# A change to a kernel

A Trainium2 kernel in raw Bass. Each change is traced through the code before it is run; then its result is given, and at the end why.

## The inputs

From the reference program:

~~~python
kernel_name = 'mk_gnn_preln_d2_gnn_r8_310ea3'
~~~

The reference program's inputs, by name, type and shape:

~~~text
x: float32 [6250, 64]
src: int32 [206250]
dst: int32 [206250]
L0_gnn_W1: float32 [64, 128]
L0_gnn_b1: float32 [128]
L0_gnn_W2: float32 [128, 128]
L0_gnn_b2: float32 [128]
L0_gnn_W3: float32 [128, 128]
L0_gnn_b3: float32 [128]
L0_gnn_W4: float32 [128, 64]
L0_gnn_b4: float32 [64]
L1_gnn_WM1: float32 [64, 128]
L1_gnn_bM1: float32 [128]
L1_gnn_WM2: float32 [128, 128]
L1_gnn_bM2: float32 [128]
L1_gnn_WM3: float32 [128, 64]
L1_gnn_bM3: float32 [64]
L1_gnn_WU1: float32 [128, 128]
L1_gnn_bU1: float32 [128]
L1_gnn_WU2: float32 [128, 128]
L1_gnn_bU2: float32 [128]
L1_gnn_WU3: float32 [128, 64]
L1_gnn_bU3: float32 [64]
~~~

## The kernel

This version passes the check below. Parts that the changes do not touch are left out, as marked.

~~~python
import numpy as np
import concourse.bass as bass
from concourse import mybir
from contextlib import ExitStack
FP32 = mybir.dt.float32
BF16 = mybir.dt.bfloat16
I32 = mybir.dt.int32
I16 = mybir.dt.int16
FP32R = mybir.dt.float32r
FP16 = mybir.dt.float16
U16 = mybir.dt.uint16
U8 = mybir.dt.uint8
# ... lines 13 to 16 left out
P = 128
N = 6250
E = 206250
F = 64
H = 128
# ... lines 22 to 31 stand in the diff
FXP = 3 * FT
TAG = 8192
SMALLEST = 2.0 ** -9
FP16_OF_BF16_ONE = 1.875
GROUP = 32
GROUPS = P // GROUP
HOT_RING = 5
CNT_RING = 3
# ... lines 40 to 42 left out
A_RING = 2
STEP = 4
SPANS = [(0, 2), (2, 6), (6, 10), (10, 14), (14, 18)] + [(w, min(w + 2 * STEP, NW)) for w in range(18, NW, 2 * STEP)]
PIECE = 7
# ... lines 47 to 54 stand in the diff
    def sb(self, name, shape, dt=FP32):
        return self.ctx.enter_context(self.nc.sbuf_tensor(f"{self.tag}_{name}", shape, dt))
    def ps(self, name, shape, dt=FP32):
        return self.ctx.enter_context(self.nc.psum_tensor(f"{self.tag}_{name}", shape, dt))
    def sem(self, name):
        return self.sems.enter_context(self.nc.semaphore(f"{self.tag}_{name}"))
# ... lines 61 to 64 left out
def group_of(u):
    return max(g for g, first in enumerate(FIRST_PAIR) if first <= u)
# ... lines 67 to 71 left out
    if u == 0:
        return range(16 * k, 16 * k + 16)
    return range(20 * k - 12 * (k > SHORT), 20 * k + 20 - 12 * (k >= SHORT))
# ... lines 75 to 84 stand in the diff
    with Phase(nc, "build", sems) as ph:
        sb = ph.sb
        h64 = sums[:, :, 0:F]
        xin = xres[:, :, :]
        parts_pad = sb("parts_pad", [P, NW, FXP], BF16)
        parts66 = parts_pad[:, :, :].rearrange("p w (t f) -> p w t f", f=FT)
        parts64 = parts66[:, :, :, 1:F + 1]
# ... lines 92 to 120 stand in the diff
        tile_no = sb("tile_no", [P, 2 * STEP, RUN], I16)
        scaled = sb("scaled", [P, 2 * STEP, RUN])
        keys_t = sb("keys_t", [P, KEY_RING, 2, P, 2], BF16)
        pairs = [sb(f"cnts{i}", [P, 2, NW, P // 2], U16) for i in range(A_RING)]
# ... lines 125 to 127 left out
        hot_lo = [sb(f"hot_lo{i}", [P, GROUP, P], BF16) for i in range(HOT_RING)]
        hot_a = [sb(f"hot_a{i}", [P, P, NA], FP16) for i in range(2)]
        tmp = pairs[A_RING - 1][:, :, :, :].rearrange("p t w f -> p (t w f)").bitcast(FP32).rearrange("p (w f) -> p w f", f=F)
        ps_cnt = [ph.ps(f"ps_cnt{i}", [P, 2, 512]) for i in range(CNT_RING)]
# ... lines 132 to 151 stand in the diff
        keys_copied = ph.sem("keys_copied")
        hot_ready = ph.sem("hot_ready")
        first_turned = ph.sem("first_keys_turned")
# ... lines 155 to 163 left out
        shares = [slice(NW * i // 4, NW * (i + 1) // 4) for i in range(4)]
        def wide(row, w):
            return stats[:, row, w, None].broadcast_to([P, w.stop - w.start, F])
        def both(u):
            return min(2, NW - 2 * u)
        sevenths = [slice(q * PIECE, (q + 1) * PIECE) for q in range(PIECES)]
        def left_over(q):
            return ps_out[q % 2][:, :, :].rearrange("p t f -> p (t f)")[:, 0:PIECE * F].rearrange("p (w f) -> p w f", f=F)
        with nc.Block() as block:
# ... lines 173 to 179 stand in the diff
                    for i in range(PIECES):
                        sp.dma_start(dram["counts"][i, :, 2 * u:2 * u + both(u), :],
                                     pairs[u % A_RING][:, 0:both(u), i * PIECE:(i + 1) * PIECE, :].bitcast(U8).rearrange("p w c d -> p w (c d)")
                                     ).then_inc(stored[u % A_RING], 16)
                for i in range(A_RING):
                    sp.wait_ge(stored[i], 16 * PIECES * len(range(i, NU, A_RING)))
# ... lines 186 to 230 stand in the diff
                done = [0]
                def link(ins):
# ... lines 233 to 268 stand in the diff
                    dve.wait_ge(edges_in[g], 16 * n)
                    src, dst = edges[:, lo:hi, :, 0], edges[:, lo:hi, :, 1]
                    link(v.tensor_scalar(tile_no[:, 0:n, :], src, 7, None, ALU.logical_shift_right))
                    v.scalar_tensor_tensor(keys[:, 0, lo:hi, :], tile_no[:, 0:n, :], float(-P), src, ALU.mult, ALU.add)
                    link(v.scalar_tensor_tensor(scaled[:, 0:n, :], dst, 64.0, tile_no[:, 0:n, :], ALU.mult, ALU.add))
                    v.tensor_tensor(keys[:, 1, lo:hi, :], scaled[:, 0:n, :],
                                    node64[:, lo:hi, None].broadcast_to([P, n, RUN]), ALU.subtract).then_inc(keyed, 1)
                def match(hot, grid, k, width, u, c, n):
                    shape = [P, n, width // 2, 2]
                    return v.tensor_tensor(hot.rearrange("p c (k t) -> p c k t", t=2),
                                           grid[:, :].rearrange("p (k t) -> p k t", t=2)[:, None, :, :].broadcast_to(shape),
                                           keys_t[:, u % KEY_RING, k, c:c + n, None, :].broadcast_to(shape), ALU.is_equal)
                def chunk_hots(u, c, n):
                    if c == 0:
                        dve.wait_ge(keys_copied, u + 1)
                        if u >= 2:
                            dve.wait_ge(counted, base(u - 1))
                    match(hot_a[u % 2][:, c:c + n, :], grid_a, 1, NA, u, c, n)
                def lane_hots(u, q):
                    s = u * GROUPS + q
                    if s >= HOT_RING:
                        dve.wait_ge(counted, counted_with(s - HOT_RING))
                    match(hot_lo[s % HOT_RING][:, :, :], grid_lo, 0, P, u, GROUP * q, GROUP).then_inc(hot_ready, 1)
                def total_pair(u):
                    n = both(u)
                    dve.wait_ge(summed_out, 2 * u + n)
                    v.tensor_reduce(sums[:, 2 * u:2 * u + n, :],
                                    ps_out[u % 2][:, 0:n, 0:3 * FX].rearrange("p w (t f) -> p w f t", t=3), AX.X,
                                    ALU.add).then_inc(totalled, 1)
                def norm_total(q):
                    v.tensor_reduce(stats[:, 0, shares[q]], xin[:, shares[q], :], AX.X, ALU.add).then_inc(summed, 1)
                def norm_mean(q):
                    dve.wait_ge(summed, q + 1)
                    v.tensor_scalar(stats[:, 1, shares[q]], stats[:, 0, shares[q]], 1.0 / F, None, ALU.mult).then_inc(averaged, 1)
                def norm_centre(q):
                    dve.wait_ge(averaged, q + 1)
                    v.tensor_tensor(h64[:, shares[q], :], xin[:, shares[q], :], wide(1, shares[q]),
                                    ALU.subtract).then_inc(centred, 1)
                def norm_squares(q):
                    dve.wait_ge(squared, q + 1)
                    v.tensor_reduce(stats[:, 2, shares[q]], tmp[:, shares[q], :], AX.X, ALU.add).then_inc(squares_summed, 1)
                def norm_invert():
                    dve.wait_ge(rooted, 1)
                    link(v.reciprocal(stats[:, 4, :], stats[:, 3, :]))
                def norm_scale(q):
# ... lines 314 to 345 stand in the diff
                for u in range(1, NU):
                    if u > 1:
                        chunk_hots(u, 0, P)
                    for q in range(GROUPS):
                        if u == 1:
                            chunk_hots(u, GROUP * q, GROUP)
                        lane_hots(u, q)
                        if q == 0 and u >= 3:
                            total_pair(u - 3)
# ... lines 355 to 362 stand in the diff
                v.tensor_copy(seen_sums[:, 0:NW:2, :], sums[:, 0:NW:2, 0:1])
                link(v.tensor_copy(seen_sums[:, 1:NW:2, :], sums[:, 1:NW:2, F:FX]))
            @block.scalar
            def _(act):
                def copy_keys(u, b):
# ... lines 368 to 370 left out
                    nc.scalar.activation(keys_t[:, u % KEY_RING, :, :, :], ps_key[b % CNT_RING][:, :, :, None].broadcast_to([P, 2, P, 2]),
                                         ACT.Identity).then_inc(keys_copied, 1)
                def copy_counts(u, k):
# ... lines 374 to 379 left out
                    act.wait_ge(counted, b + 1)
                    n = both(u)
                    d = nodes_of(u, k)
# ... lines 383 to 396 stand in the diff
                                         ACT.Identity).then_inc(keys_copied, 1)
                def copy_first(lo, hi):
                    for k in range(lo, hi):
# ... lines 400 to 403 left out
                def round1(q):
                    act.wait_ge(rest, q + 1)
                    nc.scalar.activation(parts64[:, sevenths[q], 1, 0:F], left_over(q), ACT.Identity).then_inc(part1, 1)
# ... lines 407 to 420 stand in the diff
                round0(0)
                round0(1)
                round0(2)
                round1(0)
# ... lines 425 to 431 stand in the diff
                round1(2)
                round0(5)
                round1(3)
                round2(2)
                round2(3)
                round0(6)
# ... lines 438 to 444 stand in the diff
                round2(5)
                round1(6)
                round2(6)
                copy_first(6, steps(0))
                for u in range(1, NU):
                    for k in range(steps(u)):
# ... lines 451 to 460 stand in the diff
                    pe.wait_ge(keyed, group_of(u) + 1)
                    for k in range(2):
                        last = nc.tensor.transpose(to[:, k, :], keys[:, k, 2 * u:2 * u + 2, :].rearrange("p w e -> p (w e)"),
                                                   ident_b[:, :])
                    return last
                def count(u, k):
                    b = base(u) + k
                    d = nodes_of(u, k)
                    if b >= CNT_RING:
                        pe.wait_ge(copied, b - CNT_RING + 1)
                    if b in (2, 6):
                        pe.wait_ge(keys_copied, 1 if b == 2 else 3)
                    if k == SHORT and 0 < u < NU - 2:
                        turn_keys(u + 2, ps_key[b % CNT_RING])
                    for odd in range(2):
                        kind = (BF16, FP16)[odd]
                        for j, c in enumerate(d[odd::2]):
# ... lines 478 to 480 left out
                            for t in range(both(u)):
                                e = slice(t * RUN, (t + 1) * RUN)
                                last = nc.tensor.matmul(ps_cnt[b % CNT_RING][:, t, j * NW:(j + 1) * NW],
# ... lines 484 to 486 left out
                    last.then_inc(counted, 1)
                def use(u, lo, hi):
                    for t in range(lo, hi):
                        w, c = 2 * u + t // (NW + 1), t % (NW + 1)
                        to = ps_out[u % 2][:, w % 2, 0:3 * FX].rearrange("p (t f) -> p t f", f=FX)
                        with_check = slice(w % 2, w % 2 + FX)
# ... lines 493 to 499 left out
                        if c < NW:
                            last = nc.tensor.matmul(to, cnts[u % A_RING][:, w % 2, c, :],
                                                    parts66[:, c, :, with_check], start=(c == 0), stop=False)
                        else:
                            last = nc.tensor.matmul(to, small_b[:, :], parts66[:, w, :, with_check],
# ... lines 505 to 519 stand in the diff
                        pe.wait_ge(part2, q - 1)
                    nc.tensor.matmul(left_over(q), ident[:, :], h64[:, sevenths[q], :], start=True, stop=False)
                    nc.tensor.matmul(left_over(q), minus_b[:, :], parts64[:, sevenths[q], 0, 0:F], start=False, stop=True).then_inc(rest, 1)
                def take_second(q):
                    pe.wait_ge(part1, q + 1)
                    nc.tensor.matmul(left_over(q), minus_b[:, :], parts64[:, sevenths[q], 1, 0:F], start=False, stop=True,
                                     skip_group_check=True).then_inc(rest2, 1)
                def count_first(lo, hi):
                    for k in range(lo, hi):
# ... lines 529 to 567 left out
WIDE_RING = 3
# ... lines 569 to 577 left out
def place(step, b):
# ... lines 579 to 582 left out
    if b == BLOCKS - 1:
        first = {"w3": 0, "w4": 1, "tx": 2, "th": 5, "m1": 7, "m2": 8, "m3": 9, "ty": 10}
    elif b == BLOCKS - 2:
        first = {"w3": 1, "w4": 2, "tx": 3, "th": 8, "m1": 10, "m2": 11, "m3": 12, "ty": 13}
    else:
        first = {"w3": 1, "w4": 2, "tx": 3, "th": 6, "m1": 8, "m2": 9, "m3": 10, "ty": 13}
# ... lines 589 to 598 left out
def net(nc, sems, dram, xres, sums, hT, keys, seen_sums, ident, W, Bc, left, out):
    with Phase(nc, "net", sems) as ph:
        sb = ph.sb
        first = sb("first", [P, NW, 2 * H], FP32R)
# ... lines 603 to 621 left out
        ones = sb("ones", [P, P])
        node = sb("node", [P, NW])
# ... lines 624 to 679 left out
        def half(b):
# ... lines 681 to 695 left out
        def store(sp, b):
            w = windows(b)
            sp.wait_ge(r_ready, b + 1)
            sp.dma_start(out[:, w.start * F:w.stop * F].rearrange("p (w f) -> p w f", f=F), xres[:, w, :]).then_inc(stored, 16)
        with nc.Block() as block:
            @block.sync
            def _(sp):
                for e in range(2 * BLOCKS * PIECES):
                    if e >= RAW_RING:
                        engine, n = EXPAND[e - RAW_RING]
                        sp.wait_ge(grown[engine], n)
# ... lines 707 to 715 left out
                sp.wait_ge(stored, 16 * BLOCKS)
            @block.gpsimd
            def _(pool):
# ... lines 719 to 721 left out
                def link(ins):
                    done[0] += 1
                    ins.then_inc(pool_steps, 1)
                    pool.wait_ge(pool_steps, done[0])
                def add_own(b):
                    for e in pieces(0)[b * PIECES:(b + 1) * PIECES]:
# ... lines 728 to 731 left out
                        for j, k in own_tiles(e):
                            tile = expanded[e % WIDE_RING][:, j, k, :]
                            last = nc.gpsimd.tensor_tensor(tile, tile, ident[:, :], ALU.add)
# ... lines 735 to 760 left out
            def _(dve):
# ... lines 762 to 823 left out
                def scale(b):
# ... lines 825 to 829 left out
                def take_h1(b):
                    rows, cols = lanes(b)
# ... lines 832 to 839 left out
                    for t in range(rows // F):
                        last = v.tensor_tensor(h1_parts[F:P, t * cols:(t + 1) * cols], ps_m[t * F:(t + 1) * F, 0:cols],
                                               h1_high[t * F:(t + 1) * F, 0:cols].bitcast(FP32), ALU.subtract)
                    last.then_inc(h1_lower, 1)
                    for t in range(rows // F):
                        to = slice(columns(b).start + t * cols, columns(b).start + (t + 1) * cols)
                        last = v.tensor_copy(hT[0:F, to], ps_m[t * F:(t + 1) * F, 0:cols])
# ... lines 847 to 863 left out
                def take_u3(b):
                    rows, cols = lanes(b)
# ... lines 866 to 1024 left out
            def _(pe):
# ... lines 1026 to 1081 left out
                def use2(e):
# ... lines 1083 to 1092 left out
                    for k in range(PIECE):
                        c = i * PIECE + k
                        last = nc.tensor.matmul(ps_z[b % 4][:, 0:n * P], second[:, c, :], expanded[e % WIDE_RING][:, 0:n, k, :],
# ... lines 1096 to 1099 left out
                def narrow_layer(weights, x, b):
                    rows, cols = lanes(b)
                    for t in range(rows // F):
                        last = mm(ps_ft[t * F:(t + 1) * F, 0:cols], weights, x[:, t * cols:(t + 1) * cols])
                    return last
                def turn_back(x, b):
                    rows, cols = lanes(b)
                    for j in range(cols // P):
                        last = nc.tensor.transpose(ps_check[:, j * rows:(j + 1) * rows], x[0:rows, j * P:(j + 1) * P], ident[0:rows, 0:rows])
                    return last
                def first_layers(p):
                    for b in at("m1", p):
# ... lines 1112 to 1117 left out
                        for k in range(2):
                            last = nc.tensor.matmul(ps_t[:, 0:size(b) * P], wm[k][:, :], h1_parts[:, 0:size(b) * P], start=(k == 0), stop=(k == 1))
# ... lines 1120 to 1153 left out
                    for b in at("th", p):
                        rows, cols = lanes(b)
                        pe.wait_ge(n_done, b + 1)
                        pe.wait_ge(relu3, earlier("w3", "th", b))
                        for j in range(cols // P):
                            last = nc.tensor.transpose(ps_m[0:rows, j * P:(j + 1) * P], h1[:, j * rows:(j + 1) * rows], ident[:, :])
# ... lines 1160 to 1194 left out
def general(nc, sems, a, ident, W, Bc, left, out):
    with Phase(nc, "any", sems) as ph:
        sb = ph.sb
# ... lines 1198 to 1207 left out
        ramp = sb("ramp", [P, P])
# ... lines 1209 to 1219 left out
        ps_out = [ph.ps(f"ps_out{i}", [P, 3 * H]) for i in range(2)]
# ... lines 1221 to 1223 left out
        consts, x_in, x_out = ph.sem("consts"), ph.sem("x_in"), ph.sem("x_out")
# ... lines 1225 to 1243 left out
        with nc.Block() as block:
            @block.gpsimd
            def _(pool):
                with pool.If(flag(pool) > 0):
                    kw = dict(allow_small_or_imprecise_dtypes=True)
# ... lines 1249 to 1266 left out
            def _(dve):
                v = nc.vector
                done = [0]
                def link(ins):
                    done[0] += 1
                    ins.then_inc(links, 1)
                    dve.wait_ge(links, done[0])
# ... lines 1274 to 1289 left out
                def begin(k):
                    p, width, acc, with_self = sums[k]
                    for w in range(NW):
                        if with_self:
                            link(v.tensor_tensor(total[:, 0:width], p[:, w, 2, :], p[:, w, 1, :], ALU.add))
                            v.tensor_tensor(acc[:, w, :], total[:, 0:width], p[:, w, 0, :], ALU.add).then_inc(added[k], 1)
# ... lines 1296 to 1299 left out
                def add_columns(k):
                    p, width, acc, with_self = sums[k]
                    with dve.Fori(0, NCH) as i:
                        dve.wait_ge(column_in[k], i * 32 + 32)
                        v.tensor_copy(column_f[:, :], column[:, 1:2]).then_inc(steps, 1)
                        v.tensor_tensor(src_hot[:, :, :], pairs[:, None, :, 0].broadcast_to([P, NW, P]),
                                        lane[:, :, None].broadcast_to([P, NW, P]), ALU.is_equal).then_inc(hot_ready, 1)
                        dve.wait_ge(steps, i * 2 + (2 * k * NCH + 1))
                        v.tensor_scalar(local[:, :], base[:, :], column_f[:, 0:1], -1.0, ALU.subtract, ALU.mult).then_inc(steps, 1)
                        dve.wait_ge(steps, i * 2 + (2 * k * NCH + 2))
                        v.tensor_tensor(dst_hot[:, :, :], ramp[:, None, :].broadcast_to([P, NW, P]),
                                        local[:, :, None].broadcast_to([P, NW, P]), ALU.is_equal).then_inc(hot_ready, 1)
                        for w in range(NW):
                            dve.wait_ge(scattered[k], i * NW + (w + 1))
                            v.tensor_reduce(total[:, 0:width],
                                            ps_out[w % 2][:, 0:3 * width].rearrange("p (t f) -> p f t", f=width), AX.X,
                                            ALU.add).then_inc(totalled[k], 1)
                            dve.wait_ge(totalled[k], i * NW + (w + 1))
                            v.tensor_tensor(acc[:, w, :], acc[:, w, :], total[:, 0:width], ALU.add).then_inc(added[k], 1)
                            dve.wait_ge(added[k], i * NW + (NW + w + 1))
                def network(k):
                    h, width, hidden, last, wide = nets[k]
# ... lines 1322 to 1335 left out
                with dve.If(flag(dve) > 0):
                    v.memset(eps[:, :], 1e-5)
                    dve.wait_ge(consts, 3)
                    dve.wait_ge(x_in, 16)
# ... lines 1340 to 1355 left out
            def _(act):
                def root(k):
                    act.wait_ge(summed, k + 1)
                    nc.scalar.activation(stats[:, 3, :], stats[:, 2, :], ACT.Sqrt, bias=eps[:, 0:1], scale=1.0 / F).then_inc(rooted, 1)
                def take(k):
                    width = sums[k][1]
                    with act.Fori(0, NCH) as i:
                        act.wait_ge(gathered, i + (k * NCH + 1))
                        nc.scalar.activation(message[:, 0:3 * width], ps_message[:, 0:3 * width], ACT.Identity).then_inc(taken, 1)
                def network(k):
                    hidden = nets[k][2]
                    for w in range(NW):
                        for m, (weight, bias) in enumerate(hidden):
                            act.wait_ge(product, hidden_before(k) + w * len(hidden) + m + 1)
                            nc.scalar.activation(hid[m][:, :], ps_h[:, :], ACT.Relu, bias=Bc[bias][:, 0:1]).then_inc(relued, 1)
# ... lines 1371 to 1381 left out
            def _(pe):
                def add_columns(k):
                    p, width, acc, with_self = sums[k]
                    with pe.Fori(0, NCH) as i:
                        pe.wait_ge(hot_ready, i * 2 + (2 * k * NCH + 2))
                        for c in range(NW):
                            last = nc.tensor.matmul(parted(ps_message[:, 0:3 * width], width), src_hot[:, c, :], p[:, c, :, :],
                                                    start=(c == 0), stop=(c == NW - 1))
                        last.then_inc(gathered, 1)
                        pe.wait_ge(taken, i + (k * NCH + 1))
# ... lines 1392 to 1395 left out
                def network(k):
                    h, width, hidden, last, wide = nets[k]
                    pe.wait_ge(mlp_ready, k + 1)
                    for w in range(NW):
# ... lines 1400 to 1408 left out
                        nc.tensor.matmul(ps_f[:, 0:wide], x_now, W[last][:, :], start=True, stop=True).then_inc(last_out, 1)
# ... lines 1410 to 1417 left out
_INS = ["x", "src", "dst",
# ... lines 1419 to 1421 left out
def gnn(nc, a, out):
    with ExitStack() as ctx:
        def sb(name, shape, dt=FP32):
            return ctx.enter_context(nc.sbuf_tensor(name, shape, dt))
# ... lines 1426 to 1434 left out
        ROWS = ("L0_gnn_b4", "L1_gnn_bM3", "L1_gnn_bU3")
# ... lines 1436 to 1453 left out
        with nc.sbuf_tensor("eye_ramp", [P, P], FP32) as ramp, nc.sbuf_tensor("eye_lane", [P, 1], FP32) as lane, nc.Block() as block:
            @block.gpsimd
            def _(pool):
                kw = dict(allow_small_or_imprecise_dtypes=True)
                nc.gpsimd.iota(ramp[:, :], [[1, P]], 0, 0, **kw).then_inc(idx, 1)
                nc.gpsimd.iota(lane[:, :], [[0, 1]], 0, 1, **kw).then_inc(idx, 1)
            @block.vector
            def _(dve):
                dve.wait_ge(idx, 2)
                nc.vector.tensor_scalar(ident[:, :], ramp[:, :], lane[:, 0:1], None, ALU.is_equal).then_inc(idx, 1)
                dve.wait_ge(idx, 3)
        def load_rest(sp):
# ... lines 1466 to 1468 left out
            for name in _INS[3:]:
                if name in W:
                    if name in TWICE:
                        for half in range(2):
                            sp.dma_start(W[name + "_twice"][half * F:(half + 1) * F, :], a[name]).then_inc(loaded, 16)
                    else:
                        sp.dma_start(W[name][:, :], a[name]).then_inc(loaded, 16)
                elif name in ROWS:
                    sp.dma_start(Bc[name][:, :], row(name)).then_inc(loaded, 16)
                    for half in range(2):
                        sp.dma_start(Bc[name + "_twice"][half * F:(half + 1) * F, :], a[name].rearrange("(f o) -> f o", o=1)).then_inc(loaded, 16)
                else:
                    sp.dma_start(Bc[name][:, :], a[name].rearrange("(f o) -> f o", o=1)).then_inc(loaded, 16)
            sp.dma_start(Bc["L0_gnn_b2r"][:, :], row("L0_gnn_b2")).then_inc(loaded, 16)
            sp.wait_ge(loaded, 16 * loads)
# ... lines 1484 to 1486 left out
def kernel(**inputs):
    import concourse.bacc as bacc
    from concourse.bass_utils import run_bass_kernel_spmd
    nc = bacc.Bacc("TRN2", target_bir_lowering=False, num_devices=1)
    arrays = {f"in_{name}": np.ascontiguousarray(inputs[name]) for name in _INS[3:]}
# ... lines 1492 to 1500 stand in the diff
    for name, arr in arrays.items():
        aps[name[3:]] = nc.dram_tensor(name, arr.shape, mybir.dt.from_np(arr.dtype), kind="ExternalInput").ap()
# ... lines 1503 to 1505 left out
    r = run_bass_kernel_spmd(nc, [arrays], core_ids=[0])
    return np.ascontiguousarray(r.results[0]["out"].reshape(P, NW, F).transpose(1, 0, 2).reshape(NW * P, F)[0:N])
~~~

## The check

Each version is built for the chip and then run in the instruction-level simulator with its race detector on. The run must end, and the outputs must be finite and agree with the reference within bounds. A version can fail by a data race, a semaphore race, a deadlock, NaN or inf, wrong values, a read of memory that it has not written, or a refusal by the build. The simulator fills memory that was never written with NaN and refuses most reads of bytes that still belong to an earlier tile.

## Change 1, to the kernel above

~~~diff
--- before.py
+++ after.py
@@ -22,10 +22,12 @@
 NW = -(-N // P)
 NCH = -(-E // P)
 EP = (NCH + 1) * P
-NPIV = -(-NCH // P)
 FAR = 64 * P
 RUN = 64
 NU = -(-NW // 2)
+ROWS = 64
+LOOK = 3
+LOOKS = -(-NU // LOOK)
 NA = NW + NW % 2
 FX = F + 1
 FT = F + 2
@@ -47,8 +49,7 @@
 PIECES = NW // PIECE
 BLOCKS = -(-NW // 4)
 FIRST_PAIR = [lo // 2 for lo, hi in SPANS]
-ROWS_BEHIND = {2: (4,), 3: (5,), 5: (6, 7), 6: (8,)}
-assert 4 * 512 <= NW * (P - FX) and NW <= 49 and 2 * P * NU < FAR and NW % PIECE == 0
+assert 4 * 512 <= NW * (P - FX) and NW <= 49 and 2 * P * NU < FAR and NW % PIECE == 0 and E % N == 0
 class Phase:
     def __init__(self, nc, tag, sems):
         self.nc, self.tag, self.ctx, self.sems = nc, tag, ExitStack(), sems
@@ -75,10 +76,14 @@
 def counted_with(s):
     u, q = divmod(s, GROUPS)
     return base(u) + 1 + max(k for k in range(steps(u)) if nodes_of(u, k).start < GROUP * (q + 1))
-def compare_step(g):
-    return {4: (1, 2), 5: (3, 0)}.get(g, (FIRST_PAIR[g] - 6 - 2 * (g - 6), 0))
-def starts_at(g):
-    return {3: (1, 1), 4: (2, 1), 5: (4, 1)}.get(g, (FIRST_PAIR[g] - 5 - 2 * (g - 6), 1))
+def span_of(w):
+    return w * (E // N) - (ROWS - E // N) // 2
+def first_row(w):
+    return min(max(span_of(w), 0), NCH - ROWS)
+def look(k):
+    return slice(LOOK * k, min(LOOK * k + LOOK, NU))
+def found_with(w):
+    return w // 2 // LOOK
 def keys_at(g):
     return FIRST_PAIR[g] - 2, 0
 def build(nc, sems, dram, a, xres, sums, keys, seen_sums, ident, load_rest):
@@ -92,29 +97,20 @@
         ramp = sb("ramp", [P, P])
         part = sb("part", [P, 1])
         node64 = sb("node64", [P, NW])
-        node = sb("node", [P, NW])
-        node_half = sb("node_half", [P, NW])
         grid_lo = sb("grid_lo", [P, P], BF16)
         grid_a = sb("grid_a", [P, NA], BF16)
-        ones = sb("ones", [P, P])
-        tri = sb("tri", [P, P])
         ident_b = sb("ident_b", [P, P], BF16)
         minus_b = sb("minus_b", [P, P], BF16)
         small_b = sb("small_b", [P, P], BF16)
-        piv = sb("piv", [P, NPIV], I16)
-        piv_bits = sb("piv_bits", [P, 2, NPIV], I16)
-        piv_key = sb("piv_key", [P, 2, NPIV])
-        piv_lo = sb("piv_lo", [P, NPIV, P], BF16)
-        piv_hi = sb("piv_hi", [P, NPIV, NW], BF16)
-        hist = sb("hist", [P, NW])
-        hist_sum = sb("hist_sum", [P, NW])
-        ones_w = sb("ones_w", [P, NW])
-        row_f = sb("row_f", [P, NW])
-        row128 = sb("row128", [P, NW])
-        row_i = sb("row_i", [P, NW], I32)
-        rows = sb("rows", [P, NW, P], I16)
-        below = piv_lo[:, 0:2 * STEP, :]
-        below_n = sb("below_n", [P, NW])
+        piv = sb("piv", [P, NU], I16)
+        pair_node = sb("pair_node", [P, NU])
+        piv_off = sb("piv_off", [P, NU, 2], BF16)
+        span_base = sb("span_base", [P, NW])
+        lane_share = sb("lane_share", [P, P], BF16)
+        half = sb("half", [P, 1])
+        minus_half = sb("minus_half", [P, 1], BF16)
+        row_step = sb("row_step", [P, 1], BF16)
+        sign = sb("sign", [P, 2, NU, P], BF16)
         start_i = sb("start_i", [P, NW], I32)
         edges = sb("edges", [P, NW, RUN, 2], I16)
         tag_parts = sb("tag_parts", [P, 2, NW])
@@ -132,20 +128,21 @@
         ps_out = [ph.ps(f"ps_out{i}", [P, 2, 256]) for i in range(2)]
         ps_key = [bank[:, :, :].bitcast(BF16)[:, :, 1024 - P:1024] for bank in ps_cnt]
         first_keys = [ps_key[2], ps_key[0], ps_cnt[0][:, :, :].bitcast(BF16)[:, :, 1024 - 2 * P:1024 - P]]
-        ps_hist, ps_row = ps_out[1][:, 0, 0:NW], ps_out[1][:, 0, 64:64 + NW]
+        ps_start = ps_out[1][:, 1, 256 - NW:256]
+        span_rows, span_before = [hot_lo[1 + i][:, 0:NU, :].bitcast(I16) for i in range(2)]
+        past, jump = [hot_a[1][:, :, :].bitcast(BF16).rearrange("p c a -> p (c a)")[:, i * NU * P:(i + 1) * NU * P]
+                      .rearrange("p (u e) -> p u e", e=P) for i in range(2)]
         consts = ph.sem("constants_ready")
         tags = ph.sem("tag_columns")
         links = ph.sem("vector_steps")
         piv_in = ph.sem("pivots_loaded")
         x_in = ph.sem("x_loaded")
-        piv_hot = ph.sem("pivot_one_hots")
-        hist_out = ph.sem("histogram_out")
-        hist_ready = ph.sem("histogram_ready")
-        ranked = ph.sem("pivots_ranked")
-        rows_known = ph.sem("rows_known")
-        rows_in = [ph.sem(f"rows_in{g}") for g in range(len(SPANS))]
-        compared = ph.sem("rows_compared")
-        halves_ready = ph.sem("halves_ready")
+        span_in = [ph.sem(f"span_in{i}") for i in range(2)]
+        passed = ph.sem("pivots_passed")
+        jumps = ph.sem("row_jumps")
+        selected = ph.sem("rows_selected")
+        signed = ph.sem("rows_signed")
+        ranked = ph.sem("starts_ranked")
         starts_known = ph.sem("starts_known")
         edges_in = [ph.sem(f"edges_in{g}") for g in range(len(SPANS))]
         keyed = ph.sem("keyed")
@@ -173,7 +170,9 @@
             @block.sync
             def _(sp):
                 sp.dma_start(piv[:, :], a["piv"]).then_inc(piv_in, 16)
-                sp.dma_start(xin, a["x"].rearrange("p (w f) -> p w f", f=F)).then_inc(x_in, 16)
+                for i, u in enumerate((slice(0, LOOK), slice(LOOK, NU))):
+                    sp.dma_start(span_rows[:, u, :], a["rows"].rearrange("p (u e) -> p u e", e=P)[:, u, :]).then_inc(span_in[i], 16)
+                    sp.dma_start(span_before[:, u, :], a["rows_before"].rearrange("p (u e) -> p u e", e=P)[:, u, :]).then_inc(span_in[i], 16)
                 load_rest(sp)
                 for u in range(NU):
                     sp.wait_ge(copied, base(u + 1))
@@ -186,45 +185,44 @@
             @block.gpsimd
             def _(pool):
                 kw = dict(allow_small_or_imprecise_dtypes=True)
+                for t in range(2):
+                    nc.gpsimd.iota(pair_node[t * ROWS:(t + 1) * ROWS, :], [[2 * P, NU]], t * P, 0, **kw).then_inc(consts, 1)
+                pool.wait_ge(consts, 2)
+                nc.gpsimd.iota(grid_lo[:, :], [[1, P]], 0, 0, **kw).then_inc(consts, 1)
                 nc.gpsimd.iota(ramp[:, :], [[1, P]], 0, 0, **kw).then_inc(consts, 1)
                 nc.gpsimd.iota(part[:, :], [[0, 1]], 0, 1, **kw).then_inc(consts, 1)
-                nc.gpsimd.memset(ones[:, :], 1.0).then_inc(consts, 1)
-                nc.gpsimd.memset(ones_w[:, :], 1.0).then_inc(consts, 1)
-                nc.gpsimd.iota(node[:, :], [[P, NW]], 0, 1, **kw).then_inc(consts, 1)
+                nc.gpsimd.memset(lane_share[:, :], -1.0 / P).then_inc(consts, 1)
+                nc.gpsimd.memset(half[:, :], 0.5).then_inc(consts, 1)
+                nc.gpsimd.memset(minus_half[:, :], -0.5).then_inc(consts, 1)
+                nc.gpsimd.memset(row_step[:, :], float(P)).then_inc(consts, 1)
+                inner = [w for w in range(NW) if first_row(w) == span_of(w)]
+                nc.gpsimd.iota(span_base[:, inner[0]:inner[-1] + 1], [[P * (E // N), len(inner)]], P * span_of(inner[0]) - P // 2, 0, **kw
+                               ).then_inc(consts, 1)
+                for lo, hi in ((0, inner[0]), (inner[-1] + 1, NW)):
+                    for w in range(lo, hi):
+                        last = nc.gpsimd.memset(span_base[:, w:w + 1], float(P * first_row(w) - P // 2))
+                    last.then_inc(consts, 1)
                 nc.gpsimd.iota(node64[:, :], [[64 * P, NW]], 0, 64, **kw).then_inc(consts, 1)
-                nc.gpsimd.iota(grid_lo[:, :], [[1, P]], 0, 0, **kw).then_inc(consts, 1)
                 nc.gpsimd.iota(grid_a[:, :], [[1, NA]], 0, 0, **kw).then_inc(consts, 1)
                 nc.gpsimd.memset(keys[:, :, NW:2 * NU, :], -1.0).then_inc(consts, 1)
                 nc.gpsimd.iota(tag_parts[:, 0, :], [[0, NW]], 0, 1, **kw).then_inc(tags, 1)
                 nc.gpsimd.iota(tag_parts[:, 1, :], [[P, NW]], TAG, 0, **kw).then_inc(tags, 1)
                 nc.gpsimd.memset(parts66[:, :, 2, 0:FT:F + 1], 0.0).then_inc(tags, 1)
-                def gather_rows(g, lo, hi):
+                def gather_edges(g, lo, hi):
                     for w in range(lo, hi):
-                        nc.gpsimd.indirect_dma_start(rows[:, w, :], None, a["dst_rows"],
-                                                     bass.IndirectOffsetOnAxis(ap=row_i[:, w:w + 1], axis=0)
-                                                     ).then_inc(rows_in[g], 16)
-                def gather_edges(g, lo, hi):
-                    pool.wait_ge(starts_known, g + 1)
-                    for w in range(lo, hi):
+                        if w == lo or found_with(w) != found_with(w - 1):
+                            pool.wait_ge(starts_known, found_with(w) + 1)
                         nc.gpsimd.indirect_dma_start(edges[:, w, :, :].rearrange("p e k -> p (e k)"), None, a["edges"],
                                                      bass.IndirectOffsetOnAxis(ap=start_i[:, w:w + 1], axis=0)
                                                      ).then_inc(edges_in[g], 16)
-                pool.wait_ge(rows_known, 1)
-                gather_rows(0, *SPANS[0])
-                gather_rows(1, SPANS[1][0], SPANS[1][1] - 1)
-                gather_edges(0, *SPANS[0])
-                gather_rows(1, SPANS[1][1] - 1, SPANS[1][1])
-                gather_rows(2, *SPANS[2])
-                gather_edges(1, *SPANS[1])
-                gather_rows(3, *SPANS[3])
+                for g in range(0, 3):
+                    gather_edges(g, *SPANS[g])
                 pool.wait_ge(tags, 3)
                 for t in range(2):
                     nc.gpsimd.tensor_scalar(parts66[:, :, t, 0:FT:F + 1], tag_parts[:, t, :, None].broadcast_to([P, NW, 2]), 1 / SMALLEST,
                                             None, ALU.mult).then_inc(tags, 1)
-                for g in range(2, len(SPANS)):
+                for g in range(3, len(SPANS)):
                     gather_edges(g, *SPANS[g])
-                    for later in ROWS_BEHIND.get(g, ()):
-                        gather_rows(later, *SPANS[later])
             @block.vector
             def _(dve):
                 v = nc.vector
@@ -233,36 +231,18 @@
                     done[0] += 1
                     ins.then_inc(links, 1)
                     dve.wait_ge(links, done[0])
-                def find_pivots():
-                    dve.wait_ge(consts, 3)
-                    v.tensor_scalar(tri[:, :], ramp[:, :], part[:, 0:1], None, ALU.is_gt)
-                    v.tensor_scalar(ident_b[:, :], ramp[:, :], part[:, 0:1], None, ALU.is_equal)
-                    v.tensor_scalar(minus_b[:, :], ramp[:, :], part[:, 0:1], -1.0, ALU.is_equal, ALU.mult)
-                    v.tensor_scalar(small_b[:, :], ramp[:, :], part[:, 0:1], SMALLEST, ALU.is_equal, ALU.mult)
-                    dve.wait_ge(piv_in, 16)
-                    v.tensor_scalar(piv_bits[:, 0, :], piv[:, :], 127, None, ALU.bitwise_and)
-                    link(v.tensor_scalar(piv_bits[:, 1, :], piv[:, :], 7, None, ALU.logical_shift_right))
-                    link(v.tensor_copy(piv_key[:, :, :], piv_bits[:, :, :]))
-                    v.tensor_tensor(piv_lo[:, :, :], ramp[:, None, :].broadcast_to([P, NPIV, P]),
-                                    piv_key[:, 0, :, None].broadcast_to([P, NPIV, P]), ALU.is_equal)
-                    v.tensor_tensor(piv_hi[:, :, :], ramp[:, None, 0:NW].broadcast_to([P, NPIV, NW]),
-                                    piv_key[:, 1, :, None].broadcast_to([P, NPIV, NW]), ALU.is_equal).then_inc(piv_hot, 1)
-                def sum_pivots():
-                    dve.wait_ge(hist_out, 1)
-                    link(v.tensor_copy(hist[:, :], ps_hist))
-                    dve.wait_ge(consts, 9)
-                    v.tensor_scalar(node_half[:, :], node[:, :], -0.5, None, ALU.add).then_inc(halves_ready, 1)
-                    link(v.tensor_tensor_scan(hist_sum[:, :], ones_w[:, :], hist[:, :], 0.0, ALU.mult, ALU.add))
-                    v.tensor_tensor(hist_sum[:, :], hist_sum[:, :], hist[:, :], ALU.subtract).then_inc(hist_ready, 1)
-                def find_rows():
-                    dve.wait_ge(ranked, 1)
-                    link(v.tensor_scalar(row_f[:, :], ps_row, -1.0, 0.0, ALU.add, ALU.max))
-                    v.tensor_scalar(row128[:, :], row_f[:, :], float(P), float(P // 2), ALU.mult, ALU.add)
-                    v.tensor_copy(row_i[:, :], row_f[:, :]).then_inc(rows_known, 1)
-                def find_starts(g):
-                    lo, hi = SPANS[g]
-                    dve.wait_ge(compared, hi)
-                    v.scalar_tensor_tensor(start_i[:, lo:hi], below_n[:, lo:hi], 0.5, row128[:, lo:hi], ALU.mult, ALU.add).then_inc(starts_known, 1)
+                def pass_pivots(u):
+                    shape = [P, u.stop - u.start, P // 2, 2]
+                    v.tensor_tensor(past[:, u, :].rearrange("p u (k t) -> p u k t", t=2),
+                                    grid_lo[:, :].rearrange("p (k t) -> p k t", t=2)[:, None, :, :].broadcast_to(shape),
+                                    piv_off[:, u, None, :].broadcast_to(shape), ALU.is_gt).then_inc(passed, 1)
+                def row_jumps(i, u):
+                    dve.wait_ge(span_in[i], 32)
+                    v.tensor_tensor(jump[:, u, :], span_rows[:, u, :], span_before[:, u, :], ALU.subtract).then_inc(jumps, 1)
+                def find_starts(k):
+                    lo, hi = 2 * look(k).start, min(2 * look(k).stop, NW)
+                    dve.wait_ge(ranked, k + 1)
+                    v.tensor_tensor(start_i[:, lo:hi], ps_start[:, lo:hi], span_base[:, lo:hi], ALU.add).then_inc(starts_known, 1)
                 def find_keys(g):
                     lo, hi = SPANS[g]
                     n = hi - lo
@@ -314,32 +294,42 @@
                     v.scalar_tensor_tensor(h64[:, sevenths[q], :], h64[:, sevenths[q], :], 0.0, wide(4, sevenths[q]), ALU.max,
                                            ALU.mult).then_inc(normalized, 1)
                 v.memset(eps[:, :], 1e-5 * SMALLEST ** 2)
-                find_pivots()
-                sum_pivots()
-                find_rows()
+                dve.wait_ge(consts, 5)
+                v.tensor_scalar(ident_b[:, :], ramp[:, :], part[:, 0:1], None, ALU.is_equal)
+                v.tensor_scalar(minus_b[:, :], ramp[:, :], part[:, 0:1], -1.0, ALU.is_equal, ALU.mult)
+                dve.wait_ge(piv_in, 16)
+                link(v.tensor_tensor(piv_off[:, :, :], piv[:, :, None].broadcast_to([P, NU, 2]),
+                                     pair_node[:, :, None].broadcast_to([P, NU, 2]), ALU.subtract))
+                pass_pivots(look(0))
+                row_jumps(0, look(0))
+                pass_pivots(slice(LOOK, NU))
+                v.tensor_scalar(small_b[:, :], ramp[:, :], part[:, 0:1], SMALLEST, ALU.is_equal, ALU.mult)
+                dve.wait_ge(consts, 15)
+                find_starts(0)
+                row_jumps(1, slice(LOOK, NU))
                 dve.wait_ge(x_in, 16)
                 for q in range(4):
                     norm_total(q)
+                    if 0 < q < 3:
+                        find_starts(q)
+                find_keys(0)
                 for q in range(4):
                     norm_mean(q)
                 for q in range(4):
                     norm_centre(q)
-                    if q == 1:
-                        find_starts(0)
+                chunk_hots(0, 0, GROUP)
+                lane_hots(0, 0)
                 for q in range(4):
                     norm_squares(q)
-                find_keys(0)
-                chunk_hots(0, 0, GROUP)
-                lane_hots(0, 0)
-                find_starts(1)
+                chunk_hots(0, GROUP, GROUP)
+                for k in range(3, LOOKS):
+                    find_starts(k)
+                lane_hots(0, 1)
                 norm_invert()
                 for q in range(PIECES):
                     norm_scale(q)
-                chunk_hots(0, GROUP, GROUP)
-                lane_hots(0, 1)
                 chunk_hots(0, 2 * GROUP, GROUP)
                 lane_hots(0, 2)
-                find_starts(2)
                 find_keys(1)
                 chunk_hots(0, 3 * GROUP, GROUP)
                 lane_hots(0, 3)
@@ -355,8 +345,6 @@
                         for g in range(2, len(SPANS)):
                             if (u, q) == keys_at(g):
                                 find_keys(g)
-                            if g >= 3 and (u, q) == starts_at(g):
-                                find_starts(g)
                 for u in range(NU - 3, NU):
                     total_pair(u)
                 dve.wait_ge(totalled, NU)
@@ -383,14 +371,12 @@
                     nc.scalar.activation(pairs[u % A_RING][:, 0:n, :, d.start // 2:d.stop // 2],
                                          ps_cnt[b % CNT_RING][:, 0:n, 0:len(d) // 2 * NW].rearrange("p t (n a) -> p t a n", a=NW),
                                          ACT.Copy, bias=0.01, scale=256 / FP16_OF_BF16_ONE).then_inc(copied, 1)
-                def compare_rows(g, first=0, stop=2 * STEP):
-                    lo, hi = SPANS[g]
-                    act.wait_ge(rows_in[g], 16 * (hi - lo))
-                    if g:
-                        act.wait_ge(compared, lo)
-                    for w in range(lo + first, min(lo + stop, hi)):
-                        nc.scalar.activation(below[:, w - lo, :], rows[:, w, :], ACT.Sign, bias=node_half[:, w:w + 1], scale=-1.0,
-                                             accum_out=below_n[:, w:w + 1]).then_inc(compared, 1)
+                def sign_rows(k):
+                    u = look(k)
+                    n, turns = u.stop - u.start, min(2, NW - 2 * u.start)
+                    act.wait_ge(selected, k + 1)
+                    nc.scalar.activation(sign[:, 0:turns, u, :], ps_cnt[k % CNT_RING][:, 0:turns, 0:n * P].rearrange("p t (u e) -> p t u e", e=P),
+                                         ACT.Sign, bias=half[:, 0:1]).then_inc(signed, 1)
                 def copy_first_keys(u):
                     act.wait_ge(first_turned, 1 + (u > 0))
                     nc.scalar.activation(keys_t[:, u, :, :, :], first_keys[u][:, :, :, None].broadcast_to([P, 2, P, 2]),
@@ -407,14 +393,16 @@
                 def round2(q):
                     act.wait_ge(rest2, q + 1)
                     nc.scalar.activation(parts64[:, sevenths[q], 2, 0:F], left_over(q), ACT.Identity).then_inc(part2, 1)
-                act.wait_ge(halves_ready, 1)
-                nc.scalar.activation(scaled[:, 0, 0:1], node_half[:, 0:1], ACT.Sign)
-                compare_rows(0)
+                act.dma_start(xin, a["x"].rearrange("p (w f) -> p w f", f=F)).then_inc(x_in, 16)
+                act.wait_ge(consts, 7)
+                for k in range(0, 3):
+                    sign_rows(k)
+                copy_first_keys(0)
                 for q, w in enumerate(shares):
                     act.wait_ge(centred, q + 1)
                     nc.scalar.activation(tmp[:, w, :], h64[:, w, :], ACT.Square).then_inc(squared, 1)
-                copy_first_keys(0)
-                compare_rows(1)
+                for k in range(3, LOOKS):
+                    sign_rows(k)
                 act.wait_ge(squares_summed, 4)
                 nc.scalar.activation(stats[:, 3, :], stats[:, 2, :], ACT.Sqrt, bias=eps[:, 0:1], scale=SMALLEST ** 2 / F).then_inc(rooted, 1)
                 copy_first(0, 2)
@@ -425,7 +413,6 @@
                 round0(3)
                 round1(1)
                 round2(0)
-                compare_rows(2)
                 round2(1)
                 round0(4)
                 copy_first(2, 4)
@@ -438,7 +425,6 @@
                 copy_first_keys(1)
                 copy_first_keys(2)
                 round1(4)
-                compare_rows(3)
                 copy_first(4, 6)
                 round1(5)
                 round2(4)
@@ -451,10 +437,6 @@
                         if k == SHORT and 0 < u < NU - 2:
                             copy_keys(u + 2, base(u) + k)
                         copy_counts(u, k)
-                        for g in range(4, len(SPANS)):
-                            pair, at = compare_step(g)
-                            if u == pair and 0 <= k - at < STEP:
-                                compare_rows(g, 2 * (k - at), 2 * (k - at) + 2)
             @block.tensor
             def _(pe):
                 def turn_keys(u, to):
@@ -505,15 +487,43 @@
                                                     start=False, stop=True)
                         if c == NW:
                             last.then_inc(summed_out, 1)
-                pe.wait_ge(piv_hot, 1)
-                for j in range(NPIV):
-                    last = nc.tensor.matmul(ps_hist, piv_lo[:, j, :], piv_hi[:, j, :], start=(j == 0), stop=(j == NPIV - 1))
-                last.then_inc(hist_out, 1)
-                pe.wait_ge(hist_ready, 1)
-                nc.tensor.matmul(ps_row, tri[:, :], hist[:, :], start=True, stop=False)
-                nc.tensor.matmul(ps_row, ones[:, :], hist_sum[:, :], start=False, stop=True).then_inc(ranked, 1)
+                def select_rows(k):
+                    u = look(k)
+                    n = u.stop - u.start
+                    if k >= CNT_RING:
+                        pe.wait_ge(signed, k - CNT_RING + 1)
+                    pe.wait_ge(passed, 1 + (k > 0))
+                    turns = min(2, NW - 2 * u.start)
+                    for t in range(turns):
+                        nc.tensor.matmul(ps_cnt[k % CNT_RING][:, t, 0:n * P].rearrange("p (u e) -> p u e", e=P), lane_share[:, :],
+                                         grid_lo[:, None, :].broadcast_to([P, n, P]), start=True, stop=False)
+                    pe.wait_ge(jumps, 1 + (k > 0))
+                    for j in range(n):
+                        for t in range(turns):
+                            e = slice(t * ROWS, (t + 1) * ROWS)
+                            last = nc.tensor.matmul(ps_cnt[k % CNT_RING][:, t, j * P:(j + 1) * P], jump[e, u.start + j, :],
+                                                    past[e, u.start + j, :], start=False, stop=(j == n - 1))
+                    last.then_inc(selected, 1)
+                def rank_rows(k):
+                    pe.wait_ge(signed, k + 1)
+                    for w in range(2 * look(k).start, min(2 * look(k).stop, NW)):
+                        u, t = divmod(w, 2)
+                        e = slice(t * ROWS, (t + 1) * ROWS)
+                        nc.tensor.matmul(ps_start[:, w:w + 1], sign[:, t, u, :], minus_half[:, :], start=True, stop=False)
+                        last = nc.tensor.matmul(ps_start[:, w:w + 1], past[e, u, :], row_step[e, :], start=False, stop=True)
+                    last.then_inc(ranked, 1)
                 pe.wait_ge(consts, 9)
+                for k in range(0, 3):
+                    select_rows(k)
+                for k in range(0, 3):
+                    rank_rows(k)
+                pe.wait_ge(consts, 15)
                 turn_keys(0, first_keys[0]).then_inc(first_turned, 1)
+                for first in range(3, LOOKS, 3):
+                    for k in range(first, first + 3):
+                        select_rows(k)
+                    for k in range(first, first + 3):
+                        rank_rows(k)
                 def take_first(q):
                     pe.wait_ge(part0, q + 1)
                     if q >= 2:
@@ -1492,9 +1502,15 @@
     src = np.pad(np.asarray(inputs["src"]), (0, EP - E)).astype(np.int16)
     dst = np.pad(np.asarray(inputs["dst"]), (0, EP - E), constant_values=FAR).astype(np.int16)
     arrays["in_edges"] = np.ascontiguousarray(np.stack([src, dst], axis=-1))
-    arrays["in_dst_rows"] = np.ascontiguousarray(dst.reshape(NCH + 1, P))
-    pivots = np.pad(dst.reshape(NCH + 1, P)[0:NCH, 0], (0, NPIV * P - NCH), constant_values=FAR)
-    arrays["in_piv"] = np.ascontiguousarray(pivots.reshape(NPIV, P).T)
+    rows = dst.reshape(NCH + 1, P)
+    spans = np.array([[first_row(min(2 * u + t, NW - 1)) for u in range(NU)] for t in range(2)])
+    at = spans[:, None, :] + np.arange(ROWS)[None, :, None]
+    pivots, before = rows[at, 0], rows[at - 1]
+    pivots[:, 0, :] = -1
+    before[:, 0, :, :] = P * (2 * np.arange(NU)[None, :, None] + np.arange(2)[:, None, None])
+    arrays["in_piv"] = np.ascontiguousarray(pivots.reshape(P, NU))
+    arrays["in_rows"] = np.ascontiguousarray(rows[at].reshape(P, NU * P))
+    arrays["in_rows_before"] = np.ascontiguousarray(before.reshape(P, NU * P))
     x = np.pad(np.asarray(inputs["x"]), ((0, NW * P - N), (0, 0)))
     arrays["in_x"] = np.ascontiguousarray(x.reshape(NW, P, F).transpose(1, 0, 2).reshape(P, NW * F))
     aps = {}
~~~

### Trace

1. Hunks in order.
- Constants: `NPIV` goes; `ROWS=64`, `LOOK=3`, `LOOKS` come. With NW=49 and NU=25, LOOKS=9. E/N=33 and NCH=1612. `ROWS_BEHIND` goes and the assert gains `E % N == 0`.
- Helpers: `span_of`, `first_row`, `look`, `found_with` replace `compare_step` and `starts_at`.
- SBUF: the histogram buffers and `rows` go; `pair_node`, `piv_off`, `span_base`, `lane_share`, `half`, `minus_half`, `row_step`, `sign` come.
- Views and semaphores: `ps_start` in `ps_out[1]`, `span_rows/span_before` in `hot_lo[1..2]`, `past/jump` in `hot_a[1]`; semaphores `span_in`, `passed`, `jumps`, `selected`, `signed`, `ranked`.
- Sync: span loads replace the x load, which moves to the scalar queue.
- GpSimd: new constants; the row gathers go.
- Vector: `pass_pivots`, `row_jumps`, new `find_starts`, new program order.
- Scalar: `sign_rows` replaces `compare_rows`.
- Tensor: `select_rows` and `rank_rows` replace the histogram matmuls.
- Host: two new arrays, and `in_piv` refilled.

2. Do the `consts` counts match? The increments are pair_node 2, grid_lo 3, ramp 4, part 5, lane_share 6, half 7, minus_half 8, row_step 9, span_base iota 10, its two edge memsets 11 and 12 (inner is w=1..47, because `span_of(0)=-15` is clamped to 0 and `span_of(48)=1569` to 1548), node64 13, grid_a 14, keys 15. The waits are Vector 5 and 15, Scalar 7, Tensor 9 and 15. Each lies at or above the last constant its readers need, and 15 is reached. The Pool stream waits only on its own `consts` 2 before these, so it does not depend on another engine here.

3. Host shapes. `spans` is (2,25), `at` is (2,64,25), `rows[at,0]` reshapes to (128,25), and `rows[at]` to (128,3200). `at-1` is -1 for window 0 row 0, and `before[:, 0]` overwrites that entry. The largest `at` is 1548+63=1611, inside the 1613 rows. The global `ROWS=64` is shadowed only inside `gnn`, whose own `ROWS` is a local tuple; `build` reads the global.

4. Is the arithmetic right? The forced pivot -1 makes the first window row always past. Jumps over past rows telescope to `dst - P*w`. The first matmul adds 128·(-1/128)·j = -j. Sign with bias 0.5 gives +1 for dst >= node and -1 below. `rank_rows` gives -sum/2 + 128·count, and `span_base = P*first - 64` completes P·(first+count-1) + below. Ordinary offsets stay under 256, exact in bf16; the FAR jump near 1943 may round, but its sign survives. The values agree.

5. Space and views. `past` and `jump` take 2·3200 = 6400 two-byte elements; `hot_a[1]` holds 128·50 = 6400, an exact fit. `hot_lo[i]` has 32 rows and 25 are used. `select_rows` writes at most 384 fp32 columns, in one bank per t. `ps_start` is columns 463..511 of its bank, clear of `left_over`'s 0..447. `sign` adds 12800 bytes per partition, while the removed `rows` alone gave 12544 and `piv_lo` 3328, so SBUF does not grow from this pair. The new operands use SBUF inputs and PSUM outputs for Tensor, and no PSUM on GpSimd.

6. Vector's opening by hand. After `consts` 5 and `piv_in` 16 it builds `piv_off`. `pass_pivots(look(0))` makes `passed`=1. `row_jumps(0, look(0))` waits `span_in[0]` 32 (two DMAs of 16) and makes `jumps`=1. `pass_pivots(slice(LOOK, NU))` makes `passed`=2. Then come `small_b`, `dve.wait_ge(consts, 15)`, `find_starts(0)`, and only afterwards `row_jumps(1, slice(LOOK, NU))`. `find_starts(0)` begins with `dve.wait_ge(ranked, k + 1)`, that is `ranked` >= 1.

7. Tensor's opening by hand. After `consts` 9:
- `select_rows(0)`: `passed` >= 1 holds, `pe.wait_ge(jumps, 1 + (k > 0))` asks 1 and holds. Six accumulating matmuls, `selected`=1.
- `select_rows(1)`: `passed` >= 2 holds. Two start matmuls go to `ps_cnt[1]`. Then the same wait asks `jumps` >= 2.

Who supplies the second `jumps`? `.then_inc(jumps, 1)` stands only in `row_jumps`, and its second call is behind `find_starts(0)` on Vector.

8. Can `ranked` reach 1 first? Its only increment is in `rank_rows`. The printed Tensor order is `for k in range(0, 3): select_rows(k)` followed by a separate `for k in range(0, 3): rank_rows(k)`. Hence `rank_rows(0)` is behind `select_rows(1)` in Tensor's stream. The Trainium skill ("TensorE: Matmul & The Clock Gate") lets only a weight load be pulled ahead, with matmuls in program order; a wait on the stream is not passed by the later `then_inc`. Vector is a single in-order stream too, and nothing in raw Bass moves `row_jumps(1, ...)` ahead of a wait.

The cycle is: Vector at `ranked` >= 1 (value 0) → Tensor `rank_rows(0)` → Tensor at `jumps` >= 2 (value 1) → Vector `row_jumps(1)`. No third engine touches either semaphore in the printed code, and all these program lines are printed in full.

9. Scalar meanwhile finishes `sign_rows(0)` (`selected`=1, `signed`=1) and stops in `sign_rows(1)` at `selected` >= 2. Pool stops at `starts_known` >= 1. Neither can release the pair.

10. Remaining places. `find_starts(0)` would read the bank of `ps_start` while `rank_rows(1)` writes other columns of it, with no wait between. The Trainium skill ("PSUM — Partial Sum Buffer") calls two engines on one bank and quadrant at once a collision even at disjoint columns. `select_rows(5)` would likewise write the banks of `ps_cnt[2]` with nothing ordering it after `copy_first_keys(0)`, at disjoint columns. Both need `rank_rows(0)` to have run, so neither is reached.

11. Before the stall, are any accesses unordered? `select_rows(1)` writes `ps_cnt[1]` while Scalar reads `ps_cnt[0]`: different banks. `past` for look 0 and for the rest are disjoint slices, each covered by `passed`. Nothing fails earlier.

12. Weighing: the arithmetic, counts and views hold. The circular wait between `jumps` and `ranked` depends on no timing and is met in the first microseconds of the build phase, ahead of the possible bank conflicts. The forecast is a deadlock, with Vector in `find_starts(0)` and Tensor in `select_rows(1)`.

Verdict before the run: it deadlocks (chance of passing: 2 in 100).

### Result

The version deadlocked.

~~~text
DeadlockException: Deadlock detected!
simulate(): machine quiescent with 64 timeline(s) still parked — deadlock:
  core 0 I-111: parked on SemWait { wait: SyncWait { sync_type: semaphore, id: 129, ant_name: Some("build_counts_copied"), wait_mode: sem_ge_imm, wait_value: Some(8), wait_reg: None }, receive_overhead_ns: 0 }
  core 0 I-1523: parked on SemWait { wait: SyncWait { sync_type: semaphore, id: 110, ant_name: Some("build_row_jumps"), wait_mode: sem_ge_imm, wait_value: Some(2), wait_reg: None }, receive_overhead_ns: 29 }
~~~

## Trying a fix

Steps 6 to 8 found it. I-1523, at build_row_jumps >= 2, is Tensor in `select_rows(1)`; I-111, at build_counts_copied >= 8, is Sync, starved downstream. The second `row_jumps` must precede `find_starts(0)`. Step 10's two unguarded bank overlaps become reachable, so each gets a wait.

~~~diff
--- before.py
+++ after.py
@@ -305,7 +305,7 @@
                 pass_pivots(slice(LOOK, NU))
                 v.tensor_scalar(small_b[:, :], ramp[:, :], part[:, 0:1], SMALLEST, ALU.is_equal, ALU.mult)
+                row_jumps(1, slice(LOOK, NU))
                 dve.wait_ge(consts, 15)
                 find_starts(0)
-                row_jumps(1, slice(LOOK, NU))
                 dve.wait_ge(x_in, 16)
                 for q in range(4):
@@ -507,4 +507,6 @@
                 def rank_rows(k):
                     pe.wait_ge(signed, k + 1)
+                    if k:
+                        pe.wait_ge(starts_known, k)
                     for w in range(2 * look(k).start, min(2 * look(k).stop, NW)):
                         u, t = divmod(w, 2)
@@ -520,4 +522,5 @@
                 pe.wait_ge(consts, 15)
                 turn_keys(0, first_keys[0]).then_inc(first_turned, 1)
+                pe.wait_ge(keys_copied, 1)
                 for first in range(3, LOOKS, 3):
                     for k in range(first, first + 3):
~~~

`row_jumps(1)` now needs only its two loads, so `jumps` reaches 2 and `ranked` can follow. `rank_rows(k)` waits for `find_starts(k - 1)`, which needs only `ranked` >= k; `keys_copied` >= 1 needs only `sign_rows(2)` and the turned keys. Neither wait closes a cycle, and no buffer grows. The remaining risk is a fault that the stall hid: the SBUF total already built, but the rounding of jumps and the reuse of `hot_lo` and `hot_a` have not run. Chance of passing: 83 in 100.

The patched version failed with a data race.

~~~text
PsumBankConflict: PSUM bank conflict (core 0): PE WRITE(build_ps_out1) and the earlier PE WRITE(build_ps_out1) both use PSUM bank 7, partitions 0-31, and nothing orders them: the earlier instruction is PE instruction #26 and engine PE is only synchronized with PE instructions through #8. PSUM collision: two Tensor Engine matmuls from different row tiles (stationary operands at SBUF partitions 0 and 64, tiling mode 64x128) write the same PSUM bank quadrant (partitions 0-127 and 0-127) without ordering. The PE array runs different row tiles of one tiling mode concurrently; on trn2 this is NRT error 1004 (PSUM_COLLISION) at 4 or more fp32 columns per matmul and silently wrong sums at 1-2 columns. Order the two with a semaphore wait, or put them on different banks. (neuron-cc's scheduler fences such pairs, in a pass concourse does not run; Tile serializes the accesses to each PSUM bank.)
[cut]
~~~

### A second try, on top of the first

The first try's cause was right: Tensor passed the stall, and a fault it hid shows. The message names build_ps_out1, bank 7, and two writes from row tiles at partitions 0 and 64; it is cut after its advice. `ps_start` lies there. `rank_rows` uses `past[e, u, :]` and `row_step[e, :]` with `e = slice(t * ROWS, (t + 1) * ROWS)`: even windows write the bank from rows 0 to 63, odd ones from 64 to 127, and within a look no wait separates them. The full-height `sign` matmul between them is no wait. `select_rows` and `count` have row tiles too, but give each t its own bank. A repair must drop the tiles or fence every pair. A two-column `row_step`, 128 in its own half and 0 in the other, lets one full-height matmul give the same sum.

~~~diff
--- before.py
+++ after.py
@@ -110,5 +110,5 @@
         half = sb("half", [P, 1])
         minus_half = sb("minus_half", [P, 1], BF16)
-        row_step = sb("row_step", [P, 1], BF16)
+        row_step = sb("row_step", [P, 2], BF16)
         sign = sb("sign", [P, 2, NU, P], BF16)
         start_i = sb("start_i", [P, NW], I32)
@@ -195,5 +195,4 @@
                 nc.gpsimd.memset(half[:, :], 0.5).then_inc(consts, 1)
                 nc.gpsimd.memset(minus_half[:, :], -0.5).then_inc(consts, 1)
-                nc.gpsimd.memset(row_step[:, :], float(P)).then_inc(consts, 1)
                 inner = [w for w in range(NW) if first_row(w) == span_of(w)]
                 nc.gpsimd.iota(span_base[:, inner[0]:inner[-1] + 1], [[P * (E // N), len(inner)]], P * span_of(inner[0]) - P // 2, 0, **kw
@@ -298,4 +297,6 @@
                 v.tensor_scalar(ident_b[:, :], ramp[:, :], part[:, 0:1], None, ALU.is_equal)
                 v.tensor_scalar(minus_b[:, :], ramp[:, :], part[:, 0:1], -1.0, ALU.is_equal, ALU.mult)
+                v.tensor_scalar(row_step[:, 0:1], ramp[:, ROWS:ROWS + 1], part[:, 0:1], float(P), ALU.is_gt, ALU.mult)
+                v.tensor_scalar(row_step[:, 1:2], part[:, :], float(ROWS - 1), float(P), ALU.is_gt, ALU.mult)
                 dve.wait_ge(piv_in, 16)
                 link(v.tensor_tensor(piv_off[:, :, :], piv[:, :, None].broadcast_to([P, NU, 2]),
@@ -306,5 +307,5 @@
                 v.tensor_scalar(small_b[:, :], ramp[:, :], part[:, 0:1], SMALLEST, ALU.is_equal, ALU.mult)
                 row_jumps(1, slice(LOOK, NU))
-                dve.wait_ge(consts, 15)
+                dve.wait_ge(consts, 14)
                 find_starts(0)
                 dve.wait_ge(x_in, 16)
@@ -511,14 +512,13 @@
                     for w in range(2 * look(k).start, min(2 * look(k).stop, NW)):
                         u, t = divmod(w, 2)
-                        e = slice(t * ROWS, (t + 1) * ROWS)
                         nc.tensor.matmul(ps_start[:, w:w + 1], sign[:, t, u, :], minus_half[:, :], start=True, stop=False)
-                        last = nc.tensor.matmul(ps_start[:, w:w + 1], past[e, u, :], row_step[e, :], start=False, stop=True)
+                        last = nc.tensor.matmul(ps_start[:, w:w + 1], past[:, u, :], row_step[:, t:t + 1], start=False, stop=True)
                     last.then_inc(ranked, 1)
-                pe.wait_ge(consts, 9)
+                pe.wait_ge(consts, 8)
                 for k in range(0, 3):
                     select_rows(k)
                 for k in range(0, 3):
                     rank_rows(k)
-                pe.wait_ge(consts, 15)
+                pe.wait_ge(consts, 14)
                 turn_keys(0, first_keys[0]).then_inc(first_turned, 1)
                 pe.wait_ge(keys_copied, 1)
~~~

Every write to the bank of `ps_start` now spans all 128 rows, so no two row tiles meet there. `past` is 0 or 1 in both halves, so the zero column adds nothing. Vector writes `row_step` before `passed`, on which Tensor waits. One `consts` increment is gone: 14 in all, `minus_half` is the eighth, `half` stays seventh. The risk is a later fault, in buffer reuse or values, that the run has not reached. Chance of passing: 77 in 100.

The patched version passed the check.

The run confirms that both faults are gone; the patched version was not run on a chip. The guards `starts_known` and `keys_copied` were not tested alone.

Corrections. "must precede `find_starts(0)`": ranking look 0 before `select_rows(1)` would do too. "must drop the tiles or fence every pair": separate banks would do too. "needs only `ranked` >= k": Vector's program order and `consts` count too. "needs only its two loads": Vector's earlier waits, such as `piv_in`, count too. "the zero column adds nothing": neither column of `row_step` is zero; the zeros stand in the other half of each column. The readings of I-111 and `count` rest on left-out lines.

One wait orders more than it must: `keys_copied` also holds back `select_rows(3)` and `(4)`, which write other banks than those `copy_first_keys(0)` reads.

## Why change 1 failed

The deadlock rule comes from the code: each increment sits behind the other engine's wait in program order. Before the change the opening was one chain, `piv_hot`, `hist_out`, `hist_ready`, `ranked`, in the same order on both engines. A chip would hang too, since neither wait can ever be satisfied; it was not run there.

The second fault came with the change as well. The Trainium skill (PSUM — Partial Sum Buffer) says that two TensorE writes from different row tiles of one tiling mode into one bank and quadrant collide, and queue order does not prevent it. `rank_rows` put `t` = 0 and `t` = 1 into one bank with half-height operands. The old matmuls into `ps_row` took `tri` and `ones` at full height, so they had no row tiles.

The trace in hindsight. Steps 6 to 8 decided the deadlock, and the first message confirms its Tensor half. Step 10 looked for bank conflicts between Tensor and Vector and between Tensor and Scalar, but not between two Tensor writes, and so missed the row tiles of `rank_rows`.

The two conflicts of step 10 were not reached in the failing version, and the first try put a wait before each, so no run shows them. From the code, the patched version has neither: `rank_rows(k)` waits for `starts_known` >= k, and `select_rows(5)` comes after the wait for `keys_copied` >= 1. From the code, the zero half of each column of `row_step` leaves each sum as it was.

To carry over. When a change splits producer work into parts on one engine and batches consumer steps on another, write both programs in order with semaphore values. Check that no result awaited between two producer parts is issued behind a consumer step that needs the later part. Then list the Tensor writes to each PSUM bank and quadrant by the start partition and height of their operands: where two different row tiles of one tiling mode meet without ordering, give them separate banks, put a wait or an explicit drain between them, or use full-height operands.
